# A change to a kernel

A Trainium2 kernel in raw Bass. Each change is traced through the code before it is run; then its result is given, and at the end why.

## The inputs

From the reference program:

~~~python
kernel_name = 'mk_gnn_preln_d2_gnn_r8_896af3'
_drawn_inputs = setup_inputs
def setup_inputs(seed: int=0):
    np.random.seed(seed)
    _w = jnp.asarray
    def _rec_inputs():
        import jax
        import jax.numpy as jnp
        _gk = jax.random.key(seed)
        x = -8.776e-05 + 1 * jax.random.normal(jax.random.fold_in(_gk, 1), (1250, 512), jnp.float32)
        _s = jax.random.randint(jax.random.fold_in(_gk, 2), (20000,), 0, 1250, jnp.int32)
        _d = jax.random.randint(jax.random.fold_in(_gk, 3), (20000,), 0, 1250, jnp.int32)
        _loop = jnp.arange(1250, dtype=jnp.int32)
        src = jnp.concatenate([_s, _d, _loop])
        dst = jnp.concatenate([_d, _s, _loop])
        _o = jnp.argsort(dst, stable=True)
        src = src[_o]
        dst = dst[_o]
        edge_weight = jax.random.uniform(jax.random.fold_in(_gk, 13), (41250,), jnp.float32, 0.0, 0.999998)
        return (x, src, dst, edge_weight)
    x, src, dst, edge_weight = _rec_inputs()
    def _L0_gnn_setup():
        import jax, jax.numpy as jnp
        import numpy as np
        N_NODES = 1250
        N_EDGES = 20000
        D_FEAT = 512
        OUT_CH = 512
        key = jax.random.key(seed)
        k1, k2, k3, k4 = jax.random.split(key, 4)
        x = jax.random.normal(k1, (N_NODES, D_FEAT), dtype=jnp.float32)
        edge_index = jax.random.randint(k2, (N_EDGES, 2), 0, N_NODES, dtype=jnp.int64)
        W = jax.random.normal(k3, (OUT_CH, 2 * D_FEAT), dtype=jnp.float32) / np.sqrt(2 * D_FEAT)
        b = jax.random.normal(k4, (OUT_CH,), dtype=jnp.float32) * 0.01
        return {'x': x, 'edge_index': edge_index, 'num_local_nodes': N_NODES, 'W': W, 'b': b}
    _L0_gnn_all = _L0_gnn_setup()
    _L0_gnn_in = {k: v for k, v in _L0_gnn_all.items() if k in ('W', 'b')}
    del _L0_gnn_all
    def _L1_gnn_setup():
        import jax, jax.numpy as jnp
        import numpy as np
        N_NODES = 12500
        N_EDGES = 50000
        IN_FT = 512
        OUT_FT = 512
        key = jax.random.key(seed)
        k_feat, k_ei, k_ew, k_w, k_a = jax.random.split(key, 5)
        feat = jax.random.normal(k_feat, (N_NODES, IN_FT), dtype=jnp.float32)
        edge_index = jax.random.randint(k_ei, (2, N_EDGES), 0, N_NODES, dtype=jnp.int64)
        edge_weight = jax.random.uniform(k_ew, (N_EDGES,), dtype=jnp.float32)
        bound = float(np.sqrt(6.0 / (IN_FT + OUT_FT)))
        W = jax.random.uniform(k_w, (OUT_FT, IN_FT), dtype=jnp.float32, minval=-bound, maxval=bound)
        alpha = jnp.array(0.25, dtype=jnp.float32)
        return {'feat': feat, 'edge_index': edge_index, 'edge_weight': edge_weight, 'num_nodes': N_NODES, 'W': W, 'alpha': alpha}
    _L1_gnn_all = _L1_gnn_setup()
    _L1_gnn_in = {k: v for k, v in _L1_gnn_all.items() if k in ('W', 'alpha')}
    del _L1_gnn_all
    return {'x': x, 'src': src, 'dst': dst, 'edge_weight': edge_weight, 'L0_gnn_W': _L0_gnn_in['W'], 'L0_gnn_b': _L0_gnn_in['b'], 'L1_gnn_W': _L1_gnn_in['W'], 'L1_gnn_alpha': _L1_gnn_in['alpha']}
def setup_inputs(seed=0):
    import zlib
    import numpy as np
    out = dict(_drawn_inputs(seed))
    spreads = {}
    factors = {'L0_gnn_b': 3.811}
    for name, (base, spread) in spreads.items():
        noise = np.random.default_rng([zlib.crc32(name.encode()), seed]).standard_normal(out[name].shape)
        drawn = base * np.exp(spread * noise) if base else spread * noise
        out[name] = jnp.asarray(drawn.astype(out[name].dtype))
    for name, factor in factors.items():
        out[name] = (out[name] * factor).astype(out[name].dtype)
    return out
~~~

## The kernel

This version passes the check below. Parts that the changes do not touch are left out, as marked.

~~~python
from contextlib import ExitStack
import concourse.bass as bass
from concourse import mybir
ALU = mybir.AluOpType
ACT = mybir.ActivationFunctionType
AX = mybir.AxisListType
# ... lines 7 to 12 stand in the diff
D = 512
E = 41250
BN = 125
NBLK = N // BN
NBKT = NBLK * NBLK
EROWS = 125
ECOLS = E // EROWS
TILE = 128
GRP = 4
# ... lines 22 to 31 stand in the diff
MAGIC = 12582912.0
EPS = 1e-5
IN_RANGE = "the offsets come from counts of started blocks and buckets, 1 to 10 or 100 by construction"
assert EROWS * ECOLS == E and NCOUNT * COUNT_COLS == ECOLS and NCHUNK * CCOL == ECOLS and NCHUNK % 2 == 0 and (NGRP - 4) % 4 == 0
def build(nc, x, src, dst, edge_weight, w0, b0, w1, alpha, out):
    table_dram = nc.dram_tensor("edge_table", [P * NT, FIELDS], F32).ap()
    with ExitStack() as top:
        def sb(name, shape, dt, scope=top, side="left"):
            return scope.enter_context(nc.sbuf_tensor(name, shape, dt, side=side))
        def sem(name):
            return top.enter_context(nc.semaphore(name))
# ... lines 43 to 49 stand in the diff
        ident_b = sb("ident_b", [P, P], BF16)
        alpha_t = sb("alpha_t", [P, 1], F32)
        eps_t = sb("eps_t", [P, 1], F32)
        neg_mean = sb("neg_mean", [P, NBLK], F32)
        rstd = sb("rstd", [P, NBLK], F32)
        shift = sb("shift", [P, NBLK], F32)
        scope_ab = ExitStack()
        a_hi = sb("a_hi", [BN, NBLK * D], F32R, scope_ab, "right")
        a_lo = sb("a_lo", [BN, NBLK * D], F32R, scope_ab, "right")
        b_hi = sb("b_hi", [BN, NBLK * D], F32R, scope_ab, "right")
        b_lo = sb("b_lo", [BN, NBLK * D], F32R, scope_ab, "right")
        with ExitStack() as scope:
            def sb1(name, shape, dt):
                return sb(name, shape, dt, scope)
            src_i = sb1("src_i", [EROWS, ECOLS], I32)
            dst_i = sb1("dst_i", [EROWS, ECOLS], I32)
            weight = sb1("weight", [EROWS, ECOLS], F32)
# ... lines 67 to 77 stand in the diff
            ones = sb1("ones", [P, P], F32)
            row_count = sb1("row_count", [EROWS, NBKT], F32)
            zt = sb1("zt", [EROWS, NBKT], F32)
            tiles_of = sb1("tiles_of", [EROWS, NBKT], F32)
            tiles_to = sb1("tiles_to", [EROWS, NBKT], F32)
# ... lines 83 to 101 stand in the diff
            count_ps = psum[0:EROWS, 0, 0:NBKT]
# ... lines 103 to 108 stand in the diff
            w_loaded = sem("w_loaded")
            small_in = sem("small_in")
            consts = sem("consts")
            dconst = sem("dconst")
            pool_own = sem("pool_own")
            cleared = sem("cleared")
            cleared_dram = sem("cleared_dram")
            vstep = sem("vstep")
            payload_done = sem("payload_done")
            hot_ready = sem("hot_ready")
            hot_used = sem("hot_used")
            counted = sem("counted")
            count_out = sem("count_out")
            totals = sem("totals")
            base_ready = sem("base_ready")
# ... lines 124 to 131 stand in the diff
            scattered = [sem("scattered0"), sem("scattered1")]
            table_in = sem("table_in")
            act_own = sem("act_own")
            std_ready = sem("std_ready")
            rstd_ready = sem("rstd_ready")
            tr_ready = sem("tr_ready")
            tr_out = sem("tr_out")
            h_ready = sem("h_ready")
            hT_ready = sem("hT_ready")
            ab_ps = sem("ab_ps")
            ab_hi_out = sem("ab_hi_out")
            ab_low = sem("ab_low")
            ab_out = sem("ab_out")
            with nc.Block() as block:
                @block.sync
                def _(sp):
                    sp.dma_start(src_i[:], src.rearrange("(p c) -> p c", p=EROWS)).then_inc(edges_in, 16)
                    sp.dma_start(dst_i[:], dst.rearrange("(p c) -> p c", p=EROWS)).then_inc(edges_in, 16)
                    sp.dma_start(weight[:], edge_weight.rearrange("(p c) -> p c", p=EROWS)).then_inc(weight_in, 16)
                    sp.dma_start(S[0:BN], x.rearrange("(b p) d -> p b d", p=BN)).then_inc(x_in, 16)
                    sp.dma_start(w_in[:], w0.rearrange("(o p) i -> p o i", p=P)).then_inc(w_loaded, 16)
                    sp.dma_start(bias_row[:], b0.rearrange("(a d) -> a d", a=1)).then_inc(small_in, 16)
# ... lines 154 to 163 stand in the diff
                @block.gpsimd
# ... lines 165 to 171 stand in the diff
                                       pattern=[[-1, P]], channel_multiplier=1).then_inc(consts, 1)
                    pool.affine_select(out=before[:], in_=ones[:], compare_op=ALU.is_gt, fill=0.0, base=0,
                                       pattern=[[1, P]], channel_multiplier=-1).then_inc(consts, 1)
                    pool.iota(bkt_small[:, 0:1], [[0, 1]], base=0, channel_multiplier=1,
                              allow_small_or_imprecise_dtypes=True).then_inc(consts, 1)
                    pool.wait_ge(cleared_dram, 16)
                    with pool.Fori(0, NCHUNK // 2) as it:
                        for k in range(2):
# ... lines 180 to 186 stand in the diff
                @block.vector
                def _(dve):
                    steps = [0]
                    def own(ins):
                        steps[0] += 1
                        ins.then_inc(vstep, 1)
                        dve.wait_ge(vstep, steps[0])
# ... lines 194 to 197 left out
                    own(dve.tensor_copy(node_f[:, 1, :], dst_i[:]))
                    own(dve.tensor_scalar(blk_a[:], node_f[:], -(BN - 1) / 2, 1.0 / BN, ALU.add, ALU.mult))
                    own(dve.tensor_scalar(blk_b[:], blk_a[:], MAGIC, None, ALU.add))
# ... lines 201 to 223 stand in the diff
                    own(dve.tensor_scalar(zt[:], total_ps, (TILE - 1) / 2, 1.0 / TILE, ALU.add, ALU.mult))
                    own(dve.tensor_scalar(tiles_to[:], zt[:], MAGIC, None, ALU.add))
                    own(dve.tensor_scalar(tiles_of[:], tiles_to[:], -MAGIC, None, ALU.add))
# ... lines 227 to 236 left out
                    own(dve.scalar_tensor_tensor(out=start, in0=grp_b, scalar=float(GRP), in1=first_of_blk,
                                                 op0=ALU.mult, op1=ALU.subtract))
                    own(dve.tensor_tensor(tile_base.rearrange("p (s d) -> p s d", s=NBLK),
# ... lines 240 to 293 stand in the diff
                    own(dve.tensor_copy(col_base, base_col_ps))
                    own(dve.tensor_scalar(started[:], iota[0:NBKT, :], col_base, None, ALU.is_ge))
                    own(dve.tensor_scalar(t1, n_bkt, -(NBLK - 1) / 2, 1.0 / NBLK, ALU.add, ALU.mult))
# ... lines 297 to 299 left out
                    own(dve.tensor_scalar(src_start, t1, 0.0, None, ALU.is_equal))
                    own(dve.tensor_scalar(dst_coef, src_start, -float(NBLK), 1.0, ALU.mult, ALU.add))
                    dve.memset(all_one, 1.0).then_inc(started_ready, 1)
# ... lines 303 to 315 stand in the diff
                        for k in range(COUNT_COLS):
                            mm = pe.matmul(count_ps, ident_b[0:EROWS, 0:EROWS], onehot[c % 2][:, k, :],
                                           start=(c == 0 and k == 0), stop=(c == NCOUNT - 1 and k == COUNT_COLS - 1))
                        mm.then_inc(counted if c == NCOUNT - 1 else hot_used, 1)
# ... lines 320 to 324 left out
                    for i in range(2 * KC):
                        if i >= 2:
                            pe.wait_ge(tr_out, i - 1)
                        for o in range(KC):
# ... lines 329 to 363 stand in the diff
                    act.copy(ident_b[:], ident[:]).then_inc(ab_out, 1)
                    act.mul(minus_ident[:], ident[:], -1.0).then_inc(act_own, 1)
                    act.copy(ident_r[:], ident[:]).then_inc(act_own, 1)
                    act.wait_ge(x_in, 16)
# ... lines 368 to 381 stand in the diff
                    act.wait_ge(dconst, 2)
                    act.activation(sums[:, 2, :], sums[:, 1, :], ACT.Sqrt, bias=eps_t[0:BN, :],
                                   scale=1.0 / D).then_inc(std_ready, 1)
                    for i in range(2 * KC):
# ... lines 386 to 410 stand in the diff
        hot_d = [sb(f"hot_d{k}", [P, GRP, OHW], BF16, scope) for k in range(2)]
        hot_w = sb("hot_w", [P, 2, GRP, OHW], F32R, scope)
# ... lines 413 to 418 left out
        turn_ps = psum_scope.enter_context(nc.psum_tensor("turn_ps", [BN, GRP * P], F32))
        node_ps = [psum_scope.enter_context(nc.psum_tensor(f"node_ps{k}", [BN, D], F32)) for k in range(2)]
        m_ps = psum_scope.enter_context(nc.psum_tensor("m_ps", [BN, GRP, P], F32))
        m_clear = sem("m_clear")
        hots_s = sem("hots_s")
        hots_d = sem("hots_d")
# ... lines 425 to 433 left out
        m_added = sem("m_added")
        with nc.Block() as block:
# ... lines 436 to 450 stand in the diff
                    group(it * 2 + 1, 1)
            @block.tensor
            def _(pe):
                def turn(hot, identity):
                    for j in range(GRP):
                        mm = pe.matmul(turn_ps[:, j * P:(j + 1) * P], hot[:, j, 0:BN], identity[:],
                                       start=True, stop=True)
                    mm.then_inc(turn_ready, 1)
# ... lines 459 to 463 left out
                def weights(g, k):
                    pe.wait_ge(hots_w, g * 2 + 2)
                    for j in range(GRP):
                        for f in range(2):
                            mm = pe.matmul(m_ps[:, j, 0:OHW], hot_s[k][:, j, 0:BN], hot_w[:, f, j, :],
                                           start=(f == 0), stop=(f == 1))
                    mm.then_inc(m_ready, 1)
                def offsets(g):
                    _, at = nc.values_load_multi_w_load_instructions(
# ... lines 473 to 476 left out
                def group(g, k, at, first=False, last=False):
                    a_rows = bass.ds(at[GRP], D)
                    for j in range(GRP):
# ... lines 480 to 483 left out
                        if j == 3 and not last:
                            pe.wait_ge(hots_s, g + 2)
# ... lines 486 to 490 left out
                        pe.matmul(edge_ps[j][:], ts, a_lo[:, a_rows], start=False, stop=True).then_inc(edge_ready, 1)
# ... lines 492 to 510 left out
                with pe.Fori(0, (NGRP - 4) // 4) as it:
                    at = [offsets(it * 4 + 2 + i) for i in range(4)]
# ... lines 513 to 520 left out
            def _(act):
                def group(g, k, first=False, last=False):
                    for j in range(GRP):
                        act.wait_ge(edge_ready, g * GRP + j + 1)
                        act.activation(msg_hi[j][:], edge_ps[j][:], ACT.Relu).then_inc(hi_ready, 1)
                        if j == 2 and not last:
                            act.wait_ge(turn_ready, g * 2 + 3)
                            act.copy(turned_d[1 - k][:], turn_ps[:]).then_inc(turned, 1)
                        if j == 3 and not last:
                            act.wait_ge(turn_ready, g * 2 + 4)
                            act.copy(turned_s[1 - k][:], turn_ps[:]).then_inc(turned, 1)
                act.wait_ge(turn_ready, 1)
                act.copy(turned_d[0][:], turn_ps[:]).then_inc(turned, 1)
                act.wait_ge(turn_ready, 2)
                act.copy(turned_s[0][:], turn_ps[:]).then_inc(turned, 1)
# ... lines 536 to 543 left out
            def _(dve):
                def offsets(g):
                    _, at = nc.values_load_multi_w_load_instructions(
# ... lines 547 to 550 left out
                def add_sums(g, k, at, first=False):
# ... lines 552 to 555 left out
                    rows = S.rearrange("p b d -> p (b d)")[0:BN, bass.ds(row, D)]
                    dve.tensor_tensor(rows, rows, node_ps[k][:], ALU.add).then_inc(node_added, 1)
                def add_weights(g, at, first=False):
# ... lines 559 to 572 stand in the diff
                        dve.scalar_tensor_tensor(out=msg_lo[j][:], in0=edge_ps[j][:], scalar=0.0,
                                                 in1=msg_hi[j][:].bitcast(F32), op0=ALU.max,
                                                 op1=ALU.subtract).then_inc(lo_ready, 1)
# ... lines 576 to 595 stand in the diff
                    at = [offsets(it * 4 + 1 + i) for i in range(4)]
                    for i in range(4):
# ... lines 598 to 600 left out
                at = offsets(NGRP - 1)
# ... lines 602 to 605 left out
        with ExitStack() as tail:
            def sb3(name, shape, dt):
                return sb(name, shape, dt, tail, "right")
            G = sb3("G", [BN, NBLK, D], F32)
# ... lines 610 to 618 left out
            psum = tail.enter_context(nc.psum_tensor("psum3", [P, 8, 512], F32))
# ... lines 620 to 633 left out
            with nc.Block() as block:
                @block.sync
                def _(sp):
                    sp.dma_start(w1_in[:], w1.rearrange("(o p) i -> p o i", p=P)).then_inc(w1_loaded, 16)
                    for b in range(NBLK):
                        sp.wait_ge(out_ready, b + 1)
                        sp.dma_start(out[b * BN:(b + 1) * BN, :], result[b % 2][:]).then_inc(stored[b % 2], 16)
                    for k in range(2):
                        sp.wait_ge(stored[k], 16 * (NBLK // 2))
# ... lines 643 to 670 left out
                def _(act):
# ... lines 672 to 677 left out
                    for b in range(NBLK):
                        if b >= 2:
                            act.wait_ge(tr3, KC + b - 1)
                        act.activation(h2[b % 2][:], S[0:BN, b, :], ACT.Relu, bias=shift[0:BN, b:b + 1],
                                       scale=rstd[0:BN, b:b + 1]).then_inc(h2_ready, 1)
# ... lines 683 to 742 left out
~~~

## The check

Each version is built for the chip and then run in the instruction-level simulator with its race detector on. The run must end, and the outputs must be finite and agree with the reference within bounds. A version can fail by a data race, a semaphore race, a deadlock, NaN or inf, wrong values, a read of memory that it has not written, or a refusal by the build. The simulator fills memory that was never written with NaN and refuses most reads of bytes that still belong to an earlier tile.

## Change 1, to the kernel above

~~~diff
--- before.py
+++ after.py
@@ -7,6 +7,7 @@
 F32 = mybir.dt.float32
 F32R = mybir.dt.float32r
 BF16 = mybir.dt.bfloat16
+F16 = mybir.dt.float16
 I32 = mybir.dt.int32
 P = 128
 N = 1250
@@ -22,10 +23,15 @@
 MAXT = (E + (TILE - 1) * NBKT) // TILE + NBLK * (GRP - 1)
 NGRP = MAXT // GRP
 NT = NGRP * GRP
-FIELDS = 4
+FIELDS = 2
 COUNT_COLS = 15
 NCOUNT = ECOLS // COUNT_COLS
-CCOL = 5
+CCOL = 15
+DMA_COLS = 10
+PE_COLS = CCOL - DMA_COLS
+PIECES = 5
+RING = 5
+NEXT = 3
 NCHUNK = ECOLS // CCOL
 KC = D // P
 OHW = BN + 1
@@ -43,7 +49,10 @@
         S = sb("S", [P, NBLK, D], F32)
         ident = sb("ident", [P, P], F32)
         iota = sb("iota", [P, NT], F32)
-        table = sb("table", [P, NT, FIELDS], F32)
+        local_s = sb("local_s", [P, NT], F32)
+        local_d = sb("local_d", [P, NT], F32)
+        weight_h = sb("weight_h", [P, NT], F32R)
+        weight_l = sb("weight_l", [P, NT], F32)
         expand_at = sb("expand_at", [1, NGRP, 2 * GRP], I32)
         gather_at = sb("gather_at", [1, NGRP, 2 * GRP], I32)
         ident_r = sb("ident_r", [P, P], F32R)
@@ -67,11 +76,15 @@
             node_f = sb1("node_f", [EROWS, 2, ECOLS], F32)
             blk_a = sb1("blk_a", [EROWS, 2, ECOLS], F32)
             blk_b = sb1("blk_b", [EROWS, 2, ECOLS], F32)
-            weight_hi = sb1("weight_hi", [EROWS, ECOLS], F32R)
             bucket = sb1("bucket", [EROWS, ECOLS], F32)
-            bucket_b = sb1("bucket_b", [EROWS, ECOLS], BF16)
-            iota_b = sb1("iota_b", [EROWS, NBKT], BF16)
             payload = sb1("payload", [EROWS, ECOLS, FIELDS], F32)
+            pieces = sb1("pieces", [EROWS, ECOLS, PIECES], BF16)
+            raw = sb1("raw", [P, NT, FIELDS], F32)
+            code, weight_all = raw[:, :, 0], raw[:, :, 1]
+            iota_h = sb1("iota_h", [EROWS, NT], F16)
+            hot_tile = [sb1(f"hot_tile{k}", [EROWS, NT], BF16) for k in range(RING)]
+            hot_lane = [sb1(f"hot_lane{k}", [EROWS, TILE], BF16) for k in range(RING)]
+            lane_piece = [sb1(f"lane_piece{k}", [EROWS, PIECES, TILE], BF16) for k in range(RING)]
             onehot = [sb1(f"onehot{k}", [EROWS, COUNT_COLS, NBKT], BF16) for k in range(2)]
             minus_ident = sb1("minus_ident", [P, P], F32R)
             before = sb1("before", [P, P], F32)
@@ -83,19 +96,22 @@
             tile_base = sb1("tile_base", [EROWS, NBKT], F32)
             blk_small = sb1("blk_small", [EROWS, 6, NBLK], F32)
             ones_row = sb1("ones_row", [EROWS, NBKT], F32)
-            slot_next = [sb1(f"slot_next{k}", [EROWS, NBKT], F32) for k in range(2)]
-            picked = sb1("picked", [EROWS, NBKT], F32)
+            slot_next = [sb1(f"slot_next{k}", [EROWS, NBKT], F32) for k in range(NEXT)]
+            picked = [sb1(f"picked{k}", [EROWS, NBKT], F32) for k in range(2)]
             slot = [sb1(f"slot{k}", [EROWS, CCOL], F32) for k in range(2)]
-            slot_tile = sb1("slot_tile", [EROWS, 3, CCOL], F32)
-            stage_row = [sb1(f"stage_row{k}", [EROWS, CCOL], I32) for k in range(2)]
-            stage_pay = [sb1(f"stage_pay{k}", [EROWS, CCOL, FIELDS], F32) for k in range(2)]
+            tile_no = [sb1(f"tile_no{k}", [EROWS, CCOL], F32) for k in range(2)]
+            lane = [sb1(f"lane{k}", [EROWS, CCOL], F32) for k in range(2)]
+            slot_tmp = sb1("slot_tmp", [EROWS, 2, CCOL], F32)
+            stage_row = [sb1(f"stage_row{k}", [EROWS, DMA_COLS], I32) for k in range(2)]
+            stage_pay = [sb1(f"stage_pay{k}", [EROWS, DMA_COLS, FIELDS], F32) for k in range(2)]
+            stage_piece = [sb1(f"stage_piece{k}", [EROWS, PE_COLS, PIECES], F32) for k in range(2)]
             started = sb1("started", [NBKT, NT], F32)
             bkt_small = sb1("bkt_small", [NBKT, 8], F32)
             w_in = sb1("w_in", [P, KC, 2 * D], F32)
             w0T = sb1("w0T", [P, 2 * KC, D], F32)
             bias_row = sb1("bias_row", [1, D], F32)
-            h1 = [sb1(f"h1_{k}", [BN, D], F32) for k in range(2)]
-            h1T = [sb1(f"h1T{k}", [P, KC, BN], F32) for k in range(2)]
+            h1 = sb1("h1", [BN, D], F32)
+            h1T = sb1("h1T", [P, KC, BN], F32)
             gate = sb1("gate", [P, 2], F32)
             sums = sb1("sums", [BN, 3, NBLK], F32)
             psum = scope.enter_context(nc.psum_tensor("psum1", [P, 8, 512], F32))
@@ -103,6 +119,8 @@
             total_ps = psum[0:EROWS, 0, 128:128 + NBKT]
             above_ps = psum[0:EROWS, 0, 256:256 + NBKT]
             base_col_ps = psum[0:NBKT, 0, 384:385]
+            code_ps = psum[:, 2, 0:NT]
+            weight_ps = psum[:, 3, 0:NT]
             edges_in = sem("edges_in")
             weight_in = sem("weight_in")
             x_in = sem("x_in")
@@ -124,8 +142,10 @@
             base_col = sem("base_col")
             started_ready = sem("started_ready")
             tables_ps = sem("tables_ps")
-            slots_moved = sem("slots_moved")
-            slot_found = sem("slot_found")
+            slot_step = sem("slot_step")
+            col_hot = sem("col_hot")
+            pieces_ready = sem("pieces_ready")
+            placed = sem("placed")
             slot_math = sem("slot_math")
             staged = sem("staged")
             chunk_taken = sem("chunk_taken")
@@ -154,10 +174,10 @@
                     sp.dma_start(alpha_t[:], alpha.rearrange("(a d) -> a d", a=1).to_broadcast([P, 1])).then_inc(small_in, 16)
                     sp.wait_ge(cleared, 1)
                     sp.dma_start(table_dram.rearrange("(p t) f -> p (t f)", p=P),
-                                 table.rearrange("p t f -> p (t f)")).then_inc(cleared_dram, 16)
+                                 raw.rearrange("p t f -> p (t f)")).then_inc(cleared_dram, 16)
                     for k in range(2):
-                        sp.wait_ge(scattered[k], 16 * CCOL * (NCHUNK // 2))
-                    sp.dma_start(table.rearrange("p t f -> p (t f)"),
+                        sp.wait_ge(scattered[k], 16 * DMA_COLS * (NCHUNK // 2))
+                    sp.dma_start(raw.rearrange("p t f -> p (t f)"),
                                  table_dram.rearrange("(p t) f -> p (t f)", p=P)).then_inc(table_in, 16)
                     sp.wait_ge(table_in, 16)
                     sp.wait_ge(small_in, 32)
@@ -165,7 +185,7 @@
                 def _(pool):
                     pool.iota(iota[:], [[1, NT]], base=0, channel_multiplier=0,
                               allow_small_or_imprecise_dtypes=True).then_inc(consts, 1)
-                    pool.memset(table[:], -1.0).then_inc(cleared, 1)
+                    pool.memset(raw[:], 0.0).then_inc(cleared, 1)
                     pool.memset(ones[:], 1.0).then_inc(pool_own, 1)
                     pool.wait_ge(pool_own, 1)
                     pool.affine_select(out=ident[:], in_=ones[:], compare_op=ALU.is_equal, fill=0.0, base=0,
@@ -180,7 +200,7 @@
                             pool.wait_ge(staged, it * 4 + 2 * (k + 1))
                             pool.tensor_tensor(gate[:, k:k + 1], ones[:, 0:1], ones[:, 1:2],
                                                ALU.add).then_inc(chunk_taken, 1)
-                            for c in range(CCOL):
+                            for c in range(DMA_COLS):
                                 pool.indirect_dma_start(
                                     table_dram[:, :], bass.IndirectOffsetOnAxis(ap=stage_row[k][:, c:c + 1], axis=0),
                                     stage_pay[k][:, c, :], None).then_inc(scattered[k], 16)
@@ -201,23 +221,29 @@
                     own(dve.tensor_scalar(blk_a[:], blk_b[:], -MAGIC, None, ALU.add))
                     own(dve.scalar_tensor_tensor(out=bucket[:], in0=blk_a[:, 0, :], scalar=float(NBLK),
                                                  in1=blk_a[:, 1, :], op0=ALU.mult, op1=ALU.add))
-                    own(dve.tensor_copy(bucket_b[:], bucket[:]))
                     dve.wait_ge(consts, 1)
-                    own(dve.tensor_copy(iota_b[:], iota[0:EROWS, 0:NBKT]))
                     for c in range(NCOUNT):
                         if c >= 2:
                             dve.wait_ge(hot_used, c - 1)
                         shape = [EROWS, COUNT_COLS, NBKT]
                         dve.tensor_tensor(onehot[c % 2][:],
-                                          bucket_b[:, c * COUNT_COLS:(c + 1) * COUNT_COLS].unsqueeze(2).to_broadcast(shape),
-                                          iota_b[:].unsqueeze(1).to_broadcast(shape), ALU.is_equal).then_inc(hot_ready, 1)
+                                          bucket[:, c * COUNT_COLS:(c + 1) * COUNT_COLS].unsqueeze(2).to_broadcast(shape),
+                                          iota[0:EROWS, 0:NBKT].unsqueeze(1).to_broadcast(shape), ALU.is_equal).then_inc(hot_ready, 1)
                     for k in range(2):
-                        own(dve.scalar_tensor_tensor(out=payload[:, :, k], in0=blk_a[:, k, :], scalar=-float(BN),
+                        own(dve.scalar_tensor_tensor(out=blk_b[:, k, :], in0=blk_a[:, k, :], scalar=-float(BN),
                                                      in1=node_f[:, k, :], op0=ALU.mult, op1=ALU.add))
+                    own(dve.tensor_scalar(pieces[:, :, 0], blk_b[:, 0, :], 1.0, None, ALU.add))
+                    own(dve.tensor_scalar(pieces[:, :, 1], blk_b[:, 1, :], 1.0, float(TILE), ALU.add, ALU.mult))
+                    own(dve.tensor_tensor(payload[:, :, 0], pieces[:, :, 0], pieces[:, :, 1], ALU.add))
                     dve.wait_ge(weight_in, 16)
-                    own(dve.tensor_copy(weight_hi[:], weight[:]))
-                    own(dve.tensor_copy(payload[:, :, 2], weight_hi[:].bitcast(F32)))
-                    own(dve.tensor_tensor(payload[:, :, 3], weight[:], weight_hi[:].bitcast(F32), ALU.subtract))
+                    own(dve.tensor_copy(payload[:, :, 1], weight[:]))
+                    left = weight[:]
+                    for k in range(2, PIECES):
+                        own(dve.tensor_copy(pieces[:, :, k], left))
+                        if k < PIECES - 1:
+                            own(dve.tensor_tensor(blk_b[:, k % 2, :], left, pieces[:, :, k], ALU.subtract))
+                            left = blk_b[:, k % 2, :]
+                    own(dve.tensor_copy(iota_h[:], iota[0:EROWS, :]))
                     dve.wait_ge(counted, 1)
                     dve.tensor_copy(row_count[:], count_ps).then_inc(count_out, 1)
                     dve.wait_ge(totals, 1)
@@ -240,54 +266,68 @@
                                           zt.rearrange("p (s d) -> p s d", s=NBLK),
                                           start.unsqueeze(2).to_broadcast([EROWS, NBLK, NBLK]), ALU.add))
                     dve.scalar_tensor_tensor(out=slot_next[0][:], in0=tile_base[:], scalar=float(TILE), in1=above_ps,
-                                             op0=ALU.mult, op1=ALU.add).then_inc(slots_moved, 1)
-                    dve.memset(picked[:], 0.0).then_inc(slot_found, 1)
+                                             op0=ALU.mult, op1=ALU.add).then_inc(slot_step, 1)
                     dve.wait_ge(std_ready, 1)
                     dve.reciprocal(rstd[0:BN, :], sums[:, 2, :]).then_inc(rstd_ready, 1)
                     dve.wait_ge(rstd_ready, 1)
                     dve.tensor_tensor(shift[0:BN, :], neg_mean[0:BN, :], rstd[0:BN, :], ALU.mult).then_inc(rstd_ready, 1)
-                    def slots_of_chunk(it, k, first):
+                    def hot_column(m, k, i, first):
+                        r = (k * PE_COLS + i) % RING
+                        if not first:
+                            dve.wait_ge(placed, m * PE_COLS + (i + 1 - RING))
+                        c = DMA_COLS + i
+                        dve.tensor_scalar(hot_tile[r][:], iota_h[:], tile_no[k][:, c:c + 1], None, ALU.is_equal)
+                        dve.tensor_scalar(hot_lane[r][:], iota_h[:, 0:TILE], lane[k][:, c:c + 1], None,
+                                          ALU.is_equal).then_inc(col_hot, 1)
+                    def slots_of_chunk(it, k, first=False, behind=True):
+                        m = it * 2 + k
                         for c in range(CCOL):
                             n = it * (2 * CCOL) + (k * CCOL + c)
-                            col = bucket[:, c + k * CCOL:c + k * CCOL + 1] if first else \
-                                bucket[:, bass.ds(it * (2 * CCOL) + (k * CCOL + c), 1)]
-                            now, then = slot_next[(k * CCOL + c) % 2], slot_next[(k * CCOL + c + 1) % 2]
-                            dve.wait_ge(slots_moved, n + 1)
-                            dve.wait_ge(slot_found, n + 1)
-                            if c == 0 and not (first and k == 0):
-                                dve.wait_ge(slot_math, (it * 2 + k) * 4)
-                            dve.scalar_tensor_tensor(out=picked[:], in0=iota[0:EROWS, 0:NBKT], scalar=col, in1=now[:],
-                                                     op0=ALU.is_equal, op1=ALU.mult,
-                                                     accum_out=slot[k][:, c:c + 1]).then_inc(slot_found, 1)
+                            col = bucket[:, c + k * CCOL:c + k * CCOL + 1] if first else bucket[:, bass.ds(n, 1)]
+                            now, then = slot_next[c % NEXT], slot_next[(c + 1) % NEXT]
+                            dve.wait_ge(slot_step, 1 if first and k + c == 0 else n * 2)
                             dve.scalar_tensor_tensor(out=then[:], in0=iota[0:EROWS, 0:NBKT], scalar=col, in1=now[:],
-                                                     op0=ALU.is_equal, op1=ALU.add).then_inc(slots_moved, 1)
-                        base = (it * 2 + k) * 4
-                        whole, tile_no, lane = (slot_tile[:, i, :] for i in range(3))
-                        dve.wait_ge(slot_found, it * (2 * CCOL) + (k + 1) * CCOL + 1)
+                                                     op0=ALU.is_equal, op1=ALU.add).then_inc(slot_step, 1)
+                            dve.scalar_tensor_tensor(out=picked[(k * CCOL + c) % 2][:], in0=iota[0:EROWS, 0:NBKT],
+                                                     scalar=col, in1=now[:], op0=ALU.is_equal, op1=ALU.mult,
+                                                     accum_out=slot[k][:, c:c + 1]).then_inc(slot_step, 1)
+                            if behind and c % 3 == 2:
+                                if c == 2:
+                                    dve.wait_ge(slot_math, m * 4)
+                                hot_column(m - 1, 1 - k, c // 3, first)
+                        whole, shifted = slot_tmp[:, 0, :], slot_tmp[:, 1, :]
+                        dve.wait_ge(slot_step, it * (4 * CCOL) + (2 * (k + 1) * CCOL + 1))
                         if not first:
-                            dve.wait_ge(chunk_taken, it * 2 + (k - 1))
-                            dve.wait_ge(scattered[k], it * (16 * CCOL))
+                            dve.wait_ge(chunk_taken, m - 1)
+                            dve.wait_ge(scattered[k], it * (16 * DMA_COLS))
+                            dve.wait_ge(pieces_ready, m * PE_COLS - PE_COLS)
                         if not (first and k == 0):
-                            dve.wait_ge(staged, (it * 2 + k) * 2)
+                            dve.wait_ge(staged, m * 2)
                         dve.tensor_scalar(whole, slot[k][:], -(TILE - 1) / 2, 1.0 / TILE, ALU.add, ALU.mult).then_inc(slot_math, 1)
-                        dve.wait_ge(slot_math, base + 1)
-                        dve.tensor_scalar(lane, whole, MAGIC, None, ALU.add).then_inc(slot_math, 1)
-                        dve.wait_ge(slot_math, base + 2)
-                        dve.tensor_scalar(tile_no, lane, -MAGIC, None, ALU.add).then_inc(slot_math, 1)
-                        dve.wait_ge(slot_math, base + 3)
-                        dve.scalar_tensor_tensor(out=lane, in0=tile_no, scalar=-float(TILE), in1=slot[k][:],
+                        dve.wait_ge(slot_math, m * 4 + 1)
+                        dve.tensor_scalar(shifted, whole, MAGIC, None, ALU.add).then_inc(slot_math, 1)
+                        dve.wait_ge(slot_math, m * 4 + 2)
+                        dve.tensor_scalar(tile_no[k][:], shifted, -MAGIC, None, ALU.add).then_inc(slot_math, 1)
+                        dve.wait_ge(slot_math, m * 4 + 3)
+                        dve.scalar_tensor_tensor(out=lane[k][:], in0=tile_no[k][:], scalar=-float(TILE), in1=slot[k][:],
                                                  op0=ALU.mult, op1=ALU.add).then_inc(slot_math, 1)
-                        dve.wait_ge(slot_math, base + 4)
-                        dve.scalar_tensor_tensor(out=stage_row[k][:], in0=lane, scalar=float(NT), in1=tile_no,
-                                                 op0=ALU.mult, op1=ALU.add).then_inc(staged, 1)
-                        pay = payload[:, k * CCOL:(k + 1) * CCOL, :] if first else \
-                            payload[:, bass.ds(it * (2 * CCOL) + k * CCOL, CCOL), :]
-                        dve.tensor_copy(stage_pay[k][:], pay).then_inc(staged, 1)
-                    slots_of_chunk(0, 0, True)
-                    slots_of_chunk(0, 1, True)
+                        cols = payload[:, k * CCOL:k * CCOL + DMA_COLS, :] if first else \
+                            payload[:, bass.ds(m * CCOL, DMA_COLS), :]
+                        dve.tensor_copy(stage_pay[k][:], cols).then_inc(staged, 1)
+                        dve.wait_ge(slot_math, m * 4 + 4)
+                        dve.scalar_tensor_tensor(out=stage_row[k][:], in0=lane[k][:, 0:DMA_COLS], scalar=float(NT),
+                                                 in1=tile_no[k][:, 0:DMA_COLS], op0=ALU.mult, op1=ALU.add).then_inc(staged, 1)
+                        cols = pieces[:, k * CCOL + DMA_COLS:(k + 1) * CCOL, :] if first else \
+                            pieces[:, bass.ds(m * CCOL + DMA_COLS, PE_COLS), :]
+                        dve.tensor_copy(stage_piece[k][:], cols)
+                    slots_of_chunk(0, 0, first=True, behind=False)
+                    slots_of_chunk(0, 1, first=True)
                     with dve.Fori(1, NCHUNK // 2) as it:
-                        slots_of_chunk(it, 0, False)
-                        slots_of_chunk(it, 1, False)
+                        slots_of_chunk(it, 0)
+                        slots_of_chunk(it, 1)
+                    dve.wait_ge(slot_math, NCHUNK * 4)
+                    for i in range(PE_COLS):
+                        hot_column(NCHUNK - 1, 1, i, False)
                     dve.wait_ge(consts, 4)
                     dve.wait_ge(base_col, 1)
                     n_bkt, t1, t2, t3, src_start, col_base, dst_coef, all_one = (bkt_small[:, i:i + 1] for i in range(8))
@@ -303,13 +343,23 @@
                     dve.wait_ge(tables_ps, 1)
                     own(dve.tensor_scalar(expand_at[:, :, 0:GRP], psum[0:1, 1, 0:NT].rearrange("p (g j) -> p g j", j=GRP),
                                           float(NBLK - 1), float(D), ALU.add, ALU.mult))
-                    own(dve.tensor_scalar(gather_at[:, :, 0:GRP], psum[0:1, 3, 0:NT].rearrange("p (g j) -> p g j", j=GRP),
+                    own(dve.tensor_scalar(gather_at[:, :, 0:GRP], psum[0:1, 7, 0:NT].rearrange("p (g j) -> p g j", j=GRP),
                                           -1.0, float(BN), ALU.add, ALU.mult))
                     for at in (expand_at, gather_at):
-                        own(dve.tensor_scalar(at[:, :, GRP], psum[0:1, 2, 0:NGRP], -1.0, float(D), ALU.add, ALU.mult))
+                        own(dve.tensor_scalar(at[:, :, GRP], psum[0:1, 6, 0:NGRP], -1.0, float(D), ALU.add, ALU.mult))
+                    dve.wait_ge(placed, NCHUNK * PE_COLS)
+                    dve.wait_ge(table_in, 16)
+                    own(dve.tensor_tensor(code, code, code_ps, ALU.add))
+                    own(dve.tensor_tensor(weight_all, weight_all, weight_ps, ALU.add))
+                    own(dve.tensor_scalar(local_s[:], code, -(TILE - 2) / 2, 1.0 / TILE, ALU.add, ALU.mult))
+                    own(dve.tensor_scalar(weight_l[:], local_s[:], MAGIC, None, ALU.add))
+                    own(dve.tensor_scalar(local_d[:], weight_l[:], -MAGIC, None, ALU.add))
+                    own(dve.scalar_tensor_tensor(out=local_s[:], in0=local_d[:], scalar=-float(TILE), in1=code,
+                                                 op0=ALU.mult, op1=ALU.add))
+                    own(dve.tensor_copy(weight_h[:], weight_all))
+                    own(dve.tensor_tensor(weight_l[:], weight_all, weight_h[:].bitcast(F32), ALU.subtract))
                 @block.tensor
                 def _(pe):
-                    pe.wait_ge(hot_ready, 1)
                     pe.wait_ge(ab_out, 1)
                     for c in range(NCOUNT):
                         pe.wait_ge(hot_ready, c + 1)
@@ -329,35 +379,49 @@
                             mm = pe.transpose(psum[:, 4 + i % 2, o * P:(o + 1) * P], w_in[:, o, i * P:(i + 1) * P], ident[:])
                         mm.then_inc(tr_ready, 1)
                     pe.wait_ge(small_in, 32)
-                    for b in range(NBLK):
+                    def place(it, cols, first=False):
+                        for i in cols:
+                            pe.wait_ge(pieces_ready, it * (2 * PE_COLS) + i + 1)
+                            for q in range(PIECES):
+                                mm = pe.matmul(code_ps if q < 2 else weight_ps, lane_piece[i % RING][:, q, :],
+                                               hot_tile[i % RING][:], start=(first and i == 0 and q in (0, 2)),
+                                               stop=True, skip_group_check=True)
+                            mm.then_inc(placed, 1)
+                    def product(b, m):
+                        pe.wait_ge(ab_out, b * 2 + 1)
+                        ps = psum[0:BN, 6 + m, :]
+                        if m == 0:
+                            pe.matmul(ps, ones[0:1, 0:BN], bias_row[:], start=True, stop=False)
+                        for c in range(KC):
+                            mm = pe.matmul(ps, h1T[:, c, :], w0T[:, m * KC + c, :],
+                                           start=(m == 1 and c == 0), stop=(c == KC - 1))
+                        mm.then_inc(ab_ps, 1)
+                    place(0, range(2 * PE_COLS), first=True)
+                    with pe.Fori(1, NCHUNK // 2) as it:
+                        b = it - 1
+                        pe.wait_ge(tr_out, b + 2 * KC)
                         pe.wait_ge(h_ready, b + 1)
-                        pe.wait_ge(tr_out, 2 * KC + b - 1)
                         for c in range(KC):
-                            mm = pe.transpose(psum[:, 4 + b % 2, c * BN:(c + 1) * BN], h1[b % 2][:, c * P:(c + 1) * P],
-                                              ident[0:BN, 0:BN])
+                            mm = pe.transpose(psum[:, 4, c * BN:(c + 1) * BN], h1[:, c * P:(c + 1) * P], ident[0:BN, 0:BN])
                         mm.then_inc(tr_ready, 1)
-                        pe.wait_ge(tr_out, 2 * KC + b + 1)
+                        place(it, range(0, 2))
+                        pe.wait_ge(tr_out, b + 2 * KC + 1)
+                        product(b, 0)
+                        place(it, range(2, 4))
+                        product(b, 1)
+                        place(it, range(4, 6))
                         for m in range(2):
-                            if b >= 1:
-                                pe.wait_ge(ab_out, 2 * b + m)
-                            ps = psum[0:BN, 6 + m, :]
-                            if m == 0:
-                                pe.matmul(ps, ones[0:1, 0:BN], bias_row[:], start=True, stop=False)
-                            for c in range(KC):
-                                mm = pe.matmul(ps, h1T[b % 2][:, c, :], w0T[:, m * KC + c, :],
-                                               start=(m == 1 and c == 0), stop=(c == KC - 1))
-                            mm.then_inc(ab_ps, 1)
-                        for m in range(2):
-                            pe.wait_ge(ab_hi_out, 2 * b + m + 1)
+                            pe.wait_ge(ab_hi_out, b * 2 + m + 1)
                             pe.matmul(psum[0:BN, 6 + m, :], minus_ident[0:BN, 0:BN],
-                                      (a_hi, b_hi)[m][:, b * D:(b + 1) * D], start=False, stop=True,
+                                      (a_hi, b_hi)[m][:, bass.ds(b * D, D)], start=False, stop=True,
                                       skip_group_check=True).then_inc(ab_low, 1)
-                    pe.wait_ge(slots_moved, 1)
+                        place(it, range(6, 10))
                     pe.matmul(base_col_ps, tile_base[0:1, :], ones[0:1, 0:1], start=True, stop=True).then_inc(base_col, 1)
                     pe.wait_ge(started_ready, 1)
+                    pe.wait_ge(ab_out, 2 * NBLK + 1)
                     pe.matmul(psum[0:1, 1, 0:NT], bkt_small[:, 6:7], started[:], start=True, stop=True)
-                    pe.matmul(psum[0:1, 2, 0:NGRP], bkt_small[:, 4:5], started[:, 0:NT:GRP], start=True, stop=True)
-                    pe.matmul(psum[0:1, 3, 0:NT], bkt_small[:, 7:8], started[:], start=True, stop=True).then_inc(tables_ps, 1)
+                    pe.matmul(psum[0:1, 6, 0:NGRP], bkt_small[:, 4:5], started[:, 0:NT:GRP], start=True, stop=True)
+                    pe.matmul(psum[0:1, 7, 0:NT], bkt_small[:, 7:8], started[:], start=True, stop=True).then_inc(tables_ps, 1)
                 @block.scalar
                 def _(act):
                     act.wait_ge(consts, 3)
@@ -368,14 +432,14 @@
                     steps = 2
                     for b in range(NBLK):
                         act.wait_ge(act_own, steps)
-                        act.activation(h1[0][:], S[0:BN, b, :], ACT.Identity, accum_out=sums[:, 0, b:b + 1]).then_inc(act_own, 1)
+                        act.activation(h1[:], S[0:BN, b, :], ACT.Identity, accum_out=sums[:, 0, b:b + 1]).then_inc(act_own, 1)
                         steps += 1
                     act.wait_ge(act_own, steps)
                     act.mul(neg_mean[0:BN, :], sums[:, 0, :], -1.0 / D).then_inc(act_own, 1)
                     steps += 1
                     for b in range(NBLK):
                         act.wait_ge(act_own, steps)
-                        act.activation(h1[0][:], S[0:BN, b, :], ACT.Square, bias=neg_mean[0:BN, b:b + 1],
+                        act.activation(h1[:], S[0:BN, b, :], ACT.Square, bias=neg_mean[0:BN, b:b + 1],
                                        accum_out=sums[:, 1, b:b + 1]).then_inc(act_own, 1)
                         steps += 1
                     act.wait_ge(act_own, steps)
@@ -386,25 +450,36 @@
                         act.wait_ge(tr_ready, i + 1)
                         act.copy(w0T[:, i, :], psum[:, 4 + i % 2, :]).then_inc(tr_out, 1)
                     act.wait_ge(rstd_ready, 2)
-                    def normed(b):
-                        if b >= 2:
-                            act.wait_ge(tr_ready, 2 * KC + b - 1)
-                        act.activation(h1[b % 2][:], S[0:BN, b, :], ACT.Relu, bias=shift[0:BN, b:b + 1],
-                                       scale=rstd[0:BN, b:b + 1]).then_inc(h_ready, 1)
-                    normed(0)
-                    for b in range(NBLK):
-                        act.wait_ge(tr_ready, 2 * KC + b + 1)
-                        if b >= 2:
-                            act.wait_ge(ab_ps, 2 * b - 2)
-                        act.copy(h1T[b % 2][:], psum[:, 4 + b % 2, 0:KC * BN].rearrange("p (c n) -> p c n", c=KC)).then_inc(tr_out, 1)
-                        if b + 1 < NBLK:
-                            normed(b + 1)
+                    def pieces_of(it, cols):
+                        for i in cols:
+                            act.wait_ge(col_hot, it * (2 * PE_COLS) + i + 1)
+                            for q in range(PIECES):
+                                ins = act.activation(lane_piece[i % RING][:, q, :], hot_lane[i % RING][:], ACT.Copy,
+                                                     scale=stage_piece[i // PE_COLS][:, i % PE_COLS, q:q + 1])
+                            ins.then_inc(pieces_ready, 1)
+                    def out_of_psum(b, m, part, done):
+                        cols = bass.ds(b * D, D)
+                        act.copy((a_hi, b_hi, a_lo, b_lo)[2 * part + m][:, cols], psum[0:BN, 6 + m, :]).then_inc(done, 1)
+                    pieces_of(0, range(2 * PE_COLS))
+                    with act.Fori(1, NCHUNK // 2) as it:
+                        b = it - 1
+                        act.wait_ge(tr_ready, b + 2 * KC)
+                        act.activation(h1[:], S.rearrange("p b d -> p (b d)")[0:BN, bass.ds(b * D, D)], ACT.Relu,
+                                       bias=shift[0:BN, bass.ds(b, 1)], scale=rstd[0:BN, bass.ds(b, 1)]).then_inc(h_ready, 1)
+                        pieces_of(it, range(0, 2))
+                        act.wait_ge(tr_ready, b + 2 * KC + 1)
+                        act.copy(h1T[:], psum[:, 4, 0:KC * BN].rearrange("p (c n) -> p c n", c=KC)).then_inc(tr_out, 1)
+                        pieces_of(it, range(2, 4))
+                        act.wait_ge(ab_ps, b * 2 + 1)
+                        out_of_psum(b, 0, 0, ab_hi_out)
+                        pieces_of(it, range(4, 6))
+                        act.wait_ge(ab_ps, b * 2 + 2)
+                        out_of_psum(b, 1, 0, ab_hi_out)
+                        pieces_of(it, range(6, 8))
                         for m in range(2):
-                            act.wait_ge(ab_ps, 2 * b + m + 1)
-                            act.copy((a_hi, b_hi)[m][:, b * D:(b + 1) * D], psum[0:BN, 6 + m, :]).then_inc(ab_hi_out, 1)
-                        for m in range(2):
-                            act.wait_ge(ab_low, 2 * b + m + 1)
-                            act.copy((a_lo, b_lo)[m][:, b * D:(b + 1) * D], psum[0:BN, 6 + m, :]).then_inc(ab_out, 1)
+                            act.wait_ge(ab_low, b * 2 + m + 1)
+                            out_of_psum(b, m, 1, ab_out)
+                        pieces_of(it, range(8, 10))
         scope = ExitStack()
         M = sb("M", [BN, NBKT, BN], F32, scope)
         hot_s = [sb(f"hot_s{k}", [P, GRP, OHW], F32R, scope) for k in range(2)]
@@ -436,15 +511,15 @@
             @block.gpsimd
             def _(pool):
                 def group(g, k, first=False):
-                    rows = table[:, bass.ds(g * GRP, GRP), :]
                     pool.wait_ge(hots_d, g + 1)
                     if not first:
                         pool.wait_ge(m_ready, g)
-                    for f in range(2):
+                    for f, part in enumerate((weight_h[:].bitcast(F32), weight_l)):
                         pool.tensor_tensor(hot_w[:, f], hot_d[k][:],
-                                           rows[:, :, 2 + f:3 + f].to_broadcast([P, GRP, OHW]),
+                                           part[:, bass.ds(g * GRP, GRP)].unsqueeze(2).to_broadcast([P, GRP, OHW]),
                                            ALU.mult).then_inc(hots_w, 1)
                 group(0, 0, first=True)
+                pool.memset(M[:], 0.0).then_inc(m_clear, 1)
                 group(1, 1)
                 with pool.Fori(1, NGRP // 2) as it:
                     group(it * 2, 0)
@@ -559,14 +634,16 @@
                     flat = M.rearrange("p b n -> p (b n)")
                     dve.wait_ge(m_ready, g + 1)
                     for j in range(GRP):
-                        if not (first and j == 0):
+                        if first and j == 0:
+                            dve.wait_ge(m_clear, 1)
+                        else:
                             dve.wait_ge(m_added, g * GRP + j)
                         part = flat[:, bass.ds(at[j], BN)]
                         dve.tensor_tensor(part, part, m_ps[:, j, 0:BN], ALU.add).then_inc(m_added, 1)
-                def make_hots(hot, field, g, ready):
-                    local = table[:, bass.ds(g * GRP, GRP), field:field + 1]
-                    dve.tensor_tensor(hot[:], iota[:, 0:OHW].unsqueeze(1).to_broadcast([P, GRP, OHW]),
-                                      local.to_broadcast([P, GRP, OHW]), ALU.is_equal).then_inc(ready, 1)
+                def make_hots(hot, local, g, ready):
+                    dve.tensor_tensor(hot[:], iota[:, 1:1 + OHW].unsqueeze(1).to_broadcast([P, GRP, OHW]),
+                                      local[:, bass.ds(g * GRP, GRP)].unsqueeze(2).to_broadcast([P, GRP, OHW]),
+                                      ALU.is_equal).then_inc(ready, 1)
                 def group(g, k, before, first=False, second=False, last=False):
                     for j in range(GRP):
                         dve.wait_ge(hi_ready, g * GRP + j + 1)
@@ -576,20 +653,18 @@
                         if j == 0 and not last:
                             if not first:
                                 dve.wait_ge(hots_w, g * 2)
-                            make_hots(hot_d[1 - k], 1, g + 1, hots_d)
+                            make_hots(hot_d[1 - k], local_d, g + 1, hots_d)
                         if j == 1:
                             if not last:
                                 if not first:
                                     dve.wait_ge(m_ready, g)
-                                make_hots(hot_s[1 - k], 0, g + 1, hots_s)
+                                make_hots(hot_s[1 - k], local_s, g + 1, hots_s)
                             if not first:
                                 add_sums(g - 1, 1 - k, before, first=second)
                         if j == 2 and not first:
                             add_weights(g - 1, before, first=second)
-                make_hots(hot_d[0], 1, 0, hots_d)
-                make_hots(hot_s[0], 0, 0, hots_s)
-                dve.memset(M[:], 0.0).then_inc(m_clear, 1)
-                dve.wait_ge(m_clear, 1)
+                make_hots(hot_d[0], local_d, 0, hots_d)
+                make_hots(hot_s[0], local_s, 0, hots_s)
                 group(0, 0, None, first=True)
                 group(1, 1, offsets(0), second=True)
                 with dve.Fori(0, (NGRP - 4) // 4) as it:
~~~

### Trace

1. The hunks in diff order.
- F16 is added, FIELDS becomes 2 and CCOL 15. DMA_COLS is 10, PE_COLS 5, PIECES 5, RING 5, NEXT 3.
- `table` becomes `local_s`, `local_d`, `weight_h`, `weight_l`.
- `pieces`, `raw`, `iota_h` and the rings `hot_tile`, `hot_lane`, `lane_piece` are new. `h1` and `h1T` become single.
- PSUM banks 2 and 3 become `code_ps` and `weight_ps`. Semaphores `slot_step`, `col_hot`, `pieces_ready`, `placed` are new.
- SP and Pool move `raw` and scatter 10 columns per chunk.
- DVE builds codes and pieces, pipelines the slot search, makes hot columns one chunk late, and decodes at the end.
- PE and ACT interleave placement with the block products in a loop. The tables matmuls of banks 2 and 3 move to banks 6 and 7.
- In the second block the weights come from two tensors, the M memset goes to Pool, and the hots compare against iota 1 to 126.

2. Constants. MAXT = 53950//128 + 30 = 451, NGRP = 112, NT = 448. NCHUNK = 330/15 = 22, so `Fori(1, NCHUNK // 2)` runs 10 trips, b = 0 to 9, which is NBLK. The last payload slice starts at 21*15+10 = 325 and has 5 columns, ending at 330.

3. Does SBUF still fit? Persistent left: S 20480, ident 512, iota 1792, four tables 7168, the two offset tables 7168, ident_r 512, ident_b 256, small 128, giving 38016. Right: 81920. The scope: edge inputs 3960, node_f/blk_a/blk_b 7920, bucket 1320, payload 2640, pieces 3300, raw 3584, iota_h 896, hot_tile 4480, hot_lane 1280, lane_piece 6400, onehot 6000, three 512 squares 1536, four count rows 1600, tile_base/blk_small/ones_row 1040, slot_next and picked 2000, slot group 480, staging 440, started and bkt_small 1824, w_in and w0T 32768, bias_row/h1/h1T 6096, gate and sums 128, giving 89692. The total is 209628. Rounding each tensor to 32 bytes adds about 740, so about 210368 against about 212,800. It fits by about 2.4 KB.

4. Slot search. `slot_step` starts at 1. Column n adds 2n+2 (then) and 2n+3 (picked). The wait `n * 2` covers the `then` of column n-1, which writes `now`. `then` of column n goes to `slot_next[(c+1)%3]`, last read by column n-2, whose second step is 2n-1. `picked` alternates by parity of n, also covered. 15 is divisible by 3, so each chunk begins at slot_next[0]. The chunk end waits 60*it+30*(k+1)+1: chunk 0 gives 31, chunk 1 gives 61, chunk 21 gives 661. All are exact.

5. Are `slot[k]`, `tile_no[k]` and `lane[k]` overwritten early? `slot[k]` in chunk m was read by the fourth math step of chunk m-2. Chunk m-1 passed `slot_math` >= (m-1)*4 at c == 2. `tile_no[k]` is read by the hot columns of chunk m-2, made during chunk m-1. The wait `pieces_ready` >= 5m-5 implies their `col_hot`. Its readers for `stage_row` are covered by `staged` >= 2m, and `stage_piece[k]` by the same `pieces_ready` count.

6. `dve.tensor_copy(stage_piece[k][:], cols)` has no increment. ACT reads it after `col_hot`, raised by a later DVE instruction. The Trainium skill's TensorE page calls VectorE a strict FIFO queue. The reader is another engine waiting on a later instruction's completion, so this rests on DVE finishing in order. The same holds for `hot_tile` before `hot_lane`, and for the five ACT copies before `ins.then_inc(pieces_ready, 1)`. Nothing printed breaks that order.

7. Ring reuse. Hot column i of chunk m' waits `placed` >= 5m'+i-4. For m' = 1, i = 0 that is 1, the column that used ring slot 0. For m' = 21, i = 4 it is 105, of 110 in total. `lane_piece` is written only after `col_hot`, so after the same wait.

8. Deadlock between PE, ACT and DVE? In trip it, column j = 10it+i needs `placed` >= j-4. ACT pieces 6,7 need placed 10it+3. PE gives 10it+4 after `place(it, range(2, 4))`, which needs only pieces 2,3, `tr_out` and `ab_out`. Pieces 8,9 need 10it+5, and PE has 10it+6 before its `ab_hi_out` waits. ACT's lo copies need `ab_low`, which PE raises before `place(6, 10)`. DVE at the end of chunk 2it+3 needs pieces_ready 10it+10, whose hots were issued in chunk 2it+2. No cycle closes.

9. Block products. `ab_out` starts at 1 with ident_b and rises 2 per block, so `b*2+1` frees banks 6 and 7. PE transposes into bank 4 after `tr_out` b+8. At b = 0 that is all eight weight copies. ACT overwrites `h1` after `tr_ready` b+8, and `h1T` after ab_ps 2b from the previous trip. The minus_ident matmul waits `ab_hi_out`. The final tables wait `ab_out` >= 21 before writing banks 6 and 7, and DVE reads banks 1, 6, 7 after `tables_ps`.

10. Accumulation in banks 2 and 3. `start` is true only for column 0 with q = 0 and q = 2, one per bank. Each writes all 128 partitions and 448 columns. No other matmul printed writes these banks, so by the PSUM page the written-bits stay set and later matmuls add. DVE reads after `placed` >= 110, with no PE write left there.

11. `pe.wait_ge(slots_moved, 1)` is gone: who orders `tile_base` before the base_col matmul? PE has waited on `pieces_ready`, which follows `col_hot`, issued after `tile_base` passed its own wait. The read of `above_ps` in bank 0 is behind the same chain.

12. Scatter. Pool waits `staged` 2 per chunk. Each parity has 11 chunks of 10 DMAs, 1760 in all, matching SP's wait. DVE waits 160*it before restaging. `raw` is zeroed, copied out, then reloaded after the scatters; DVE waits `table_in` 16.

13. Values. Piece 0 is s+1 <= 125 and piece 1 is (d+1)*128 <= 16000, both exact in bf16. Three bf16 pieces carry an fp32 weight. Each slot is filled by one route, the other giving 0. The decode of (code-63)/128 has fraction (s1-63)/128, within half, so MAGIC gives d1. Empty code 0 decodes to 0,0 and matches none of iota 1..126. iota_h reaches 447, exact in fp16.

14. Operands. Each add with PSUM has one PSUM input. Pool touches only SBUF. Pointer scalars are fp32 [P,1], at register offsets on ACT in `shift` and `rstd`. DVE already uses such a scalar for `bucket`.

15. M memset on Pool. It follows group 0, which needs only `hots_d` 1. DVE's first add waits `m_clear` 1, later adds follow through `m_added`. Pool's group 1 then waits `m_ready` 1, which does not depend on M. The left-out tail is unseen.

16. Weighing. No fault was found. The riskiest new access is ACT's read of `stage_piece`, closed by `act.wait_ge(col_hot, ...)` with in-order DVE completion. The remaining doubts are the tight space and the builder's view of dynamic bias operands. The forecast is a pass.

Verdict before the run: it passes the check (chance of passing: 77 in 100).

### Result

The version passed the check.

## Why change 1 passed

A near version deadlocked:

~~~text
DeadlockException: Deadlock detected!
simulate(): machine quiescent with 24 timeline(s) still parked — deadlock:
  Core 0: PE waits for ACT, ACT waits for PE.
  The program has branches, so an instruction said to be still to come may never run.
  Core 0: PE is stuck at I-1481 (Matmult, kernel.py:396): ab_out (Sem141) is 1 and must be >= 2. ACT I-1790 (TensorCopy, kernel.py:462) would add 1, but comes 15 instructions after I-1772, where ACT is stuck; 1 more instruction would add to it.
[cut]
~~~

From that version to this one:

~~~diff
--- before.py
+++ after.py
@@ -389,5 +389,5 @@
                             mm.then_inc(placed, 1)
                     def product(b, m):
-                        pe.wait_ge(ab_out, b * 2 + 1 + m)
+                        pe.wait_ge(ab_out, b * 2 + 1)
                         ps = psum[0:BN, 6 + m, :]
                         if m == 0:
~~~

The tight spot is the reuse of PSUM banks 6 and 7 inside `product(b, m)`. `ab_out` starts at 1 (the `ident_b` copy) and gains 2 per block, from the low copies. `pe.wait_ge(ab_out, b * 2 + 1)` therefore asks that both low copies of every earlier block are done: 1 for b = 0, 3 for b = 1, 19 for b = 9. That frees both banks, so one threshold serves m = 0 and m = 1.

The near version asked `b * 2 + 1 + m`. At b = 0, m = 1 that is 2. The message shows PE held with `ab_out` at 1, needing 2, and the missing add in an ACT instruction 15 behind the one where ACT is stuck. By the code, that add is the first low copy of the same block. It needs `ab_low`, which PE raises only after `product(b, 1)`. ACT is likely parked at `act.wait_ge(ab_ps, b * 2 + 2)`, which only `product(0, 1)` can meet; the cut message does not print ACT's wait.

The rule comes from the code's counts: a wait may not need an increment that lies behind its own later work. In the passing version PE's earlier `place` calls need only pieces that ACT issues before its `ab_ps` waits, so the interleaving moves on.

The trace in hindsight. Steps 8 and 9 decided it: step 9 counts `ab_out` as 1 plus 2 per block and finds that `b*2+1` frees banks 6 and 7, and step 8 finds no cycle, though it names `ab_out` without walking product(b, 1) against the low copies. Their numbers recount correctly, as do 209628 bytes, 661 steps, 105 of 110 placed columns and 1760 per parity. Step 2 misnames one slice: the 5 columns from 325 are the last `pieces` slice, while the last `payload` slice starts at 21*15 = 315 and has 10 columns; both stay within 330. Step 6 rests on in-order DVE and ACT completion, inferred from the strict FIFO queue; the pass shows that the checker accepts it and settles nothing about the chip. Step 3's rounding of about 740 bytes was an assumption; the build fitting settles the space doubt. The pass also settles the register-offset bias operands for the checker. Step 15 leaves an unseen tail.

To carry over. When matmul work is interleaved with copies in a loop and one semaphore guards two PSUM banks, compute each wait's threshold for the first block and check that the increment it needs does not lie behind the waiting engine's own later instructions.
